# A change to a kernel

A Trainium2 kernel in raw Bass. Each change is traced through the code before it is run; then its result is given, and at the end why.

## The inputs

From the reference program:

~~~python
kernel_name = 'mk_perceiver_d1_seqx_r2_a6c956'
~~~

The reference program's inputs, by name, type and shape:

~~~text
x: float32 [8, 64, 512]
ctx_1024: float32 [8, 1601, 512]
L0_xattn_Wq: float32 [512, 512]
L0_xattn_bq: float32 [512]
L0_xattn_Wk: float32 [512, 512]
L0_xattn_bk: float32 [512]
L0_xattn_Wv: float32 [512, 512]
L0_xattn_bv: float32 [512]
L0_xattn_ln_gamma: float32 [512]
L0_xattn_ln_beta: float32 [512]
L0_attn_q_weight: float32 [512, 16, 32]
L0_attn_v_weight: float32 [512, 16, 32]
L0_attn_out_w: float32 [512, 512]
L0_attn_out_b: float32 [512]
L0_ffn_w_q: float32 [512, 512]
L0_ffn_w_k: float32 [512, 512]
L0_ffn_w_gate: float32 [512, 64]
L0_ffn_value_experts: float32 [8, 8, 512, 64]
L0_ffn_output_experts: float32 [8, 8, 64, 512]
~~~

## The kernel

This version passes the check below. Parts that the changes do not touch are left out, as marked.

~~~python
from contextlib import ExitStack
from math import sqrt
import concourse.bass as bass
from concourse import mybir
F32 = mybir.dt.float32
F32R = mybir.dt.float32r
BF16 = mybir.dt.bfloat16
ALU = mybir.AluOpType
ACT = mybir.ActivationFunctionType
AX_X = mybir.AxisListType.X
P = 128
MASKED = -1e30
LN_EPS = 1e-5
def perceiver_block(nc, a, out):
    B, S, D = a["x"].shape
    T = a["ctx_1024"].shape[1]
    N = B * S
    KC = D // P
    NT = N // P
# ... lines 20 to 22 left out
    NSLOT = CH * ROWS + 1
    H1 = 16
    D1 = D // H1
    H2 = 8
    D2 = D // H2
    NE = 8
    NG = S // 16
    INV1 = 1.0 / sqrt(D1)
    SCALE2 = float(D2) ** -0.5
    NADD = NSLOT - 1
    SUMMED = [ROWS * c + ROWS - 1 for c in range(CH)] + [NADD]
    assert (N, D, KC, NT, CH, NG) == (512, 512, 4, 4, 3, 4) and 0 < REM < P
    with ExitStack() as ctx:
        def sb(name, shape, dt=F32):
            return ctx.enter_context(nc.sbuf_tensor(name, shape, dt))
        def sem(name):
            return ctx.enter_context(nc.semaphore(name))
        raw = sb("raw", [P, NSLOT, D])
        hi = sb("hi", [P, NSLOT, D], F32R)
        lo = sb("lo", [P, NSLOT, D], F32R)
        xres = sb("xres", [P, NT, D])
        xn = sb("xn", [P, NT, D])
        qT = sb("qT", [P, KC, N])
        g32 = sb("g32", [P, KC, D])
        mb = sb("mb", [P, KC, D])
        wk = sb("wk", [P, KC, D])
        kv = sb("kv", [P, B, D])
        sx = sb("sx", [P, B, D])
        wvh = sb("wvh", [P, KC, D], F32R)
        wvl = sb("wvl", [P, KC, D], F32R)
# ... lines 53 to 59 stand in the diff
        identb = sb("identb", [P, P], BF16)
        headmask = sb("headmask", [P, P])
        samepos = sb("samepos", [P, P])
        sqb = sb("sqb", [P, NG, H1])
# ... lines 64 to 70 stand in the diff
        mv = sb("mv", [P, NT, 2])
        vareps = sb("vareps", [P, NT])
        rstd = sb("rstd", [P, NT])
        negmax = sb("negmax", [P, 2, 4])
        rz = sb("rz", [P, 2, 4])
# ... lines 76 to 86 stand in the diff
        wg_lo = lo[:, 8, :].rearrange("p (k n) -> p k n", n=P)
        sxf = sx[:, :, :].rearrange("p b d -> p (b d)")
        vv = sxf[:, 0:NG * H1 * (D1 + 1)].rearrange("p (g h e) -> p g h e", g=NG, h=H1)
# ... lines 90 to 97 left out
        gmax = sb("gmax", [P, NT * H2])
        acc = ctx.enter_context(nc.psum_tensor("acc", [P, 3, 512], F32))
        mir = ctx.enter_context(nc.psum_tensor("mir", [P, 3, 512], F32))
        bank = [acc[:, n, :] for n in range(3)] + [mir[:, n, :] for n in range(3)] + [
# ... lines 102 to 108 stand in the diff
        s_stats, s_aggr, s_var, s_rstd, s_norm = (
            [sem(f"{s}{n}") for n in range(4)] for s in ("s_stats", "s_aggr", "s_var", "s_rstd", "s_norm"))
        xT_mm, xT_hi, xT_lo = sem("xT_mm"), sem("xT_hi"), sem("xT_lo")
# ... lines 112 to 122 stand in the diff
        d_mm, d_exp, d_kept, sqb_mm, sqb_done, sv_mm, sv_rz, sv_done = (
            sem(s) for s in ("d_mm", "d_exp", "d_kept", "sqb_mm", "sqb_done", "sv_mm", "sv_rz", "sv_done"))
        lg_mm, mx_done, nm_done, e_done, eT_mm, eT_done, pv_mm, rz_done, pv_done = (
            sem(s) for s in ("lg_mm", "mx_done", "nm_done", "e_done", "eT_mm", "eT_done", "pv_mm", "rz_done", "pv_done"))
# ... lines 127 to 133 left out
        W_Q1, W_OUT, W_Q2, W_K2, W_VE, W_OE = 0, 1, 2, 3, 4, 4 + NE
        w_fixed = [a["qw"], a["owT"], a["wq2"], a["wk2"]]
        def blocks(w):
            return w.rearrange("(k p) n -> p k n", p=P)
        def half(h):
            return slice(4 * h, 4 * h + 4)
# ... lines 140 to 143 left out
        def last_block(t):
            return t[:, 15 * P:16 * P]
# ... lines 146 to 152 stand in the diff
            pe.matmul(dst, wh, xh, start=first, stop=False)
            pe.matmul(dst, wh, xl, start=False, stop=False)
            return pe.matmul(dst, wl, xh, start=False, stop=last)
        @block.sync
        def _(sp):
# ... lines 158 to 173 left out
            def next_ctx(b, c):
                sp.wait_ge(ctx_sum, b * NADD + (SUMMED[c] - NADD))
                load_ctx(b, c)
            next_ctx(1, 0)
# ... lines 178 to 209 stand in the diff
            sp.wait_ge(w_lo, 3)
            sp.dma_start(raw[:, half(0), :], blocks(a["wq2"])).then_inc(ld_w[0], 16)
            sp.wait_ge(w_lo, 4)
            sp.dma_start(raw[:, half(1), :], blocks(a["wk2"])).then_inc(ld_w[1], 16)
# ... lines 214 to 230 left out
        def _(pool):
            pool.memset(ident[:, :], 0.0).then_inc(consts, 1)
            pool.memset(identb[:, :], 0.0).then_inc(consts, 1)
            pool.memset(headmask[:, :], 1.0).then_inc(consts, 1)
# ... lines 235 to 240 stand in the diff
            for e in range(NE):
                pool.memset(tie4[:, :, e], float(NE - e)).then_inc(consts, 1)
            pool.wait_ge(consts, 8 + NE)
            for m in (ident, identb):
# ... lines 245 to 252 left out
            def rstd_of(n, i):
                pool.wait_ge(s_var[n], i + 1)
                pool.tensor_tensor(rstd[:, i:i + 1], vareps[:, i:i + 1], expo[:, 0:1], ALU.pow).then_inc(s_rstd[n], 1)
# ... lines 256 to 273 left out
            def masks():
# ... lines 275 to 289 left out
                pool.affine_select(out=cz[:, :, 0, :], in_=cz[:, :, 0, :], compare_op=ALU.is_ge, fill=MASKED, base=S - 1,
                                   pattern=[[0, 4], [0, S]], channel_multiplier=-1).then_inc(bfconst, 1)
            sums(0, True)
# ... lines 293 to 325 stand in the diff
            pool.wait_ge(sv_mm, H1 // 2)
            pool.memset(vals[:, :, :, :], 0.0).then_inc(v_zero, 1)
            pool.wait_ge(v_zero, 1)
            pool.memset(vals[:, :, :, D2:D2 + 1], 1.0).then_inc(v_zero, 1)
            def add_values(e):
                for i in range(NT):
                    pool.wait_ge(v_gated, e * NT + i + 1)
                    v = vals[:, i, :, 0:D2]
                    pool.tensor_tensor(v, v, tmp[:, i % 2, :].rearrange("p (h k) -> p h k", k=D2), ALU.add).then_inc(v_added, 1)
            with pool.Fori(0, NE) as e:
                add_values(e)
        @block.scalar
# ... lines 338 to 344 stand in the diff
                act.wait_ge(ld_ctx[c], b * 16 + 16)
                if not first:
                    act.wait_ge(gram_mm, b * 4 + c - 3)
                act.activation(hi[0:k, r, :], raw[0:k, r, :], ACT.Copy).then_inc(ctx_hi, 1)
            def cross_rows(b, first):
                act.wait_ge(gram_mm, b * 4 + 4)
                if not first:
                    act.wait_ge(mir_mm, b)
# ... lines 353 to 358 stand in the diff
                    act.wait_ge(gt_mm, b)
                act.activation(upper(g32f, 5 * P), acc[:, :, 0:3 * P], ACT.Copy).then_inc(g_up, 1)
                act.activation(last_block(g32f), acc[:, 2, 3 * P:4 * P], ACT.Copy).then_inc(g_up, 1)
            def gh_high(b, first):
                if first:
                    act.wait_ge(q_mm, KC)
                else:
                    act.wait_ge(m_mm, b * 4)
                    act.wait_ge(gl_done, b * 3)
                act.wait_ge(g_add, b * 5 + 5)
                act.wait_ge(gt_mm, b + 1)
                act.activation(lower(ghf), mir[:, 0:2, :].rearrange("p m n -> p (m n)")[:, 0:6 * P].rearrange("p (m n) -> p m n", m=3),
# ... lines 371 to 378 stand in the diff
                ctx_high(0, c, True)
            act.wait_ge(ld_wq, 16)
            act.activation(wvh[:, :, :], mb[:, :, :], ACT.Copy).then_inc(w_hi, 1)
            xT_high(0)
# ... lines 383 to 388 left out
            with act.Fori(1, B - 1) as b:
# ... lines 390 to 393 left out
                m_copy(b - 1)
                gh_high(b, False)
# ... lines 396 to 421 stand in the diff
            act.wait_ge(sqb_mm, 1)
            act.activation(sqb[:, :, :], bank[4][:, 0:NG * H1].rearrange("p (g h) -> p g h", h=H1), ACT.Copy,
                           scale=-INV1).then_inc(sqb_done, 1)
            act.wait_ge(sqb_done, 1)
            def nearness(h):
                act.wait_ge(d_mm, h // 2 + 1)
                if h >= 8:
                    act.wait_ge(sv_mm, h // 2 - 3)
                for g in range(NG):
                    cols = slice(g * P, (g + 1) * P)
# ... lines 432 to 487 left out
        def _(pe):
            def value_query_products():
                pe.wait_ge(ld_qv, 32)
                pe.wait_ge(q_done, KC)
                for c in range(KC):
                    for k in range(KC):
                        cols = slice(c * P, (c + 1) * P)
                        mm = pe.matmul(bank[7][:, cols], kv[:, k, cols], kv[:, 4 + k, cols], start=(k == 0), stop=(k == KC - 1))
                mm.then_inc(c_mm, 1)
            def transposes(n):
                for i in range(NT):
                    pe.wait_ge(s_norm[(None, 2, 3)[n]], i + 1)
                    for k in range(KC):
                        mm = pe.transpose(bank[k][:, i * P:(i + 1) * P], xn[:, i, k * P:(k + 1) * P], ident[:, :])
                        if i == NT - 1:
                            mm.then_inc(xT_mm, 1)
# ... lines 504 to 513 left out
            def first_queries(part):
# ... lines 515 to 517 left out
                for c in (2 * part, 2 * part + 1):
                    if part:
                        pe.wait_ge(q_done, c - 1)
                    for k in range(KC):
                        cols = slice(c * P, (c + 1) * P)
                        mm = three(pe, bank[6 + c % 2][:, :], wvh[:, k, cols], wvl[:, k, cols], gh[:, k, :], gl[:, k, :],
                                   k == 0, k == KC - 1)
                    mm.then_inc(q_mm, 1)
            def project(wh, wl, banks, n):
# ... lines 527 to 533 stand in the diff
                    mm.then_inc(q_mm, 1)
            def gram(b, first):
                for c in range(CH + 1):
                    if first and c >= 2:
                        first_transposes(c - 2)
                    r, kk = chunk(c)
                    pe.wait_ge(ctx_lo, b * 4 + c + 1)
                    for t in range(r.start, r.stop):
                        start, stop = t == 0, t == NSLOT - 1
                        if start and not first:
                            pe.wait_ge(g_add, b * 5)
                        block = [slice(m * P, (m + 1) * P) for m in range(KC)]
                        hb = hi[0:kk, t, :].rearrange("p (j n) -> p j n", n=P)
                        lb = lo[0:kk, t, :].rearrange("p (j n) -> p j n", n=P)
                        w = hi[0:kk, t, block[0]]
                        pe.matmul(acc[:, 0, 0:3 * P], w, hb[:, 0:3, :], start=start, stop=False, skip_group_check=True)
                        pe.matmul(acc[:, 0, P:3 * P], w, lb[:, 1:3, :], start=False, stop=stop, skip_group_check=True)
                        pe.matmul(mir[:, 2, 0:2 * P], w, lb[:, 0:4:3, :], start=start, stop=stop, skip_group_check=True)
                        w = hi[0:kk, t, block[1]]
                        pe.matmul(acc[:, 1, 0:3 * P], w, hb[:, 1:4, :], start=start, stop=False, skip_group_check=True)
                        pe.matmul(acc[:, 1, P:3 * P], w, lb[:, 2:4, :], start=False, stop=stop, skip_group_check=True)
                        pe.matmul(mir[:, 2, 2 * P:4 * P], w, lb[:, 0:2, :], start=False, stop=stop, skip_group_check=True)
                        w = hi[0:kk, t, block[2]]
                        pe.matmul(acc[:, 2, 0:2 * P], w, hb[:, 2:4, :], start=start, stop=stop, skip_group_check=True)
                        if start and not first:
                            pe.wait_ge(gl_done, b * 3 - 2)
                        pe.matmul(mir[:, 0, :], w, lb, start=start, stop=stop, skip_group_check=True)
                        w = hi[0:kk, t, block[3]]
                        pe.matmul(acc[:, 2, 2 * P:4 * P], w, hb[:, 0:4:3, :], start=False, stop=stop, skip_group_check=True)
                        mm = pe.matmul(mir[:, 1, :], w, lb, start=start, stop=stop, skip_group_check=True)
                    mm.then_inc(gram_mm, 1)
            def mirror(b):
                pe.wait_ge(cr_act, b * 2 + 2)
                pe.wait_ge(cr_dve, b + 1)
                c2, c3 = cross[:, 0, :], cross[:, 1, :]
                blk = lambda row, n: row[:, n * P:(n + 1) * P]
                c01 = cross[:, 2, :]
                for m, row in enumerate(((blk(c01, 0), blk(c01, 2), blk(c2, 0)),
                                         (blk(c01, 3), blk(c2, 1), blk(c3, 1)),
                                         (blk(c2, 2), blk(c3, 2), blk(c01, 1), blk(c3, 3)))):
                    for n, src in enumerate(row):
                        mm = pe.transpose(mir[:, m, n * P:(n + 1) * P], src, ident[:, :])
                mm.then_inc(mir_mm, 1)
            def g_transposes(b):
                pe.wait_ge(g_add, b * 5 + 5)
# ... lines 579 to 611 stand in the diff
            first_queries(1)
            value_query_products()
# ... lines 614 to 667 stand in the diff
                    mm = pe.matmul(bank[g][:, c * P:(c + 1) * P], qT[:, c, g * P:(g + 1) * P], cb[:, c, :], start=True, stop=True)
                mm.then_inc(vv_mm, 1)
            for c in range(KC):
                pe.wait_ge(qq_done, c + 1)
                for g in range(NG):
                    mm = pe.matmul(bank[4][:, g * H1 + 4 * c:g * H1 + 4 * c + 4], xn[:, c, g * P:(g + 1) * P],
                                   headmask[:, :].rearrange("p (h d) -> p h d", d=D1)[:, :, 0], start=True, stop=True)
            mm.then_inc(sqb_mm, 1)
            def distances(p):
                heads = (2 * p, 2 * p + 1)
                c = p // 2
                if p == 0:
                    pe.wait_ge(vv_done, NG)
                if p % 2 == 0:
                    pe.wait_ge(qq_lo, c + 1)
                if p >= 2:
                    pe.wait_ge(d_exp, 8 * (p - 1))
                for h in heads:
                    j = slice(D1 * (h % 4), D1 * (h % 4) + D1)
                    pe.matmul(bank[h % 4][:, :], neghalf[j, :], wvh[j, c, :], start=True, stop=False)
                for h in heads:
                    j = slice(D1 * (h % 4), D1 * (h % 4) + D1)
                    pe.matmul(bank[h % 4][:, :], neghalf[j, :], wvl[j, c, :], start=False, stop=False)
                for g in range(NG):
                    cols = slice(g * P, (g + 1) * P)
# ... lines 693 to 734 left out
            for i in range(NT):
                for k in range(KC):
# ... lines 737 to 739 left out
                    rows = slice(i * P, (i + 1) * P)
# ... lines 741 to 759 left out
            def logits_2(u):
# ... lines 761 to 768 left out
                for n in range(4):
                    h = 2 * n + hh
                    j, c, rows = slice(D2 * (h % 2), D2 * (h % 2) + D2), h // 2, slice(i * P, (i + 1) * P)
# ... lines 772 to 778 left out
            def value_products(e, slot, first):
                pe.wait_ge(w_lo, e + 7)
                for i in range(NT):
# ... lines 782 to 785 left out
                    for k in range(KC):
                        rows = slice(i * P, (i + 1) * P)
# ... lines 788 to 810 left out
            def output_products(e, slot, bh, bl, first, last, between=lambda: None):
                pe.wait_ge(w_lo, e + (7 + NE))
                for i in range(NT):
                    if i == 2:
                        between()
                    for k in range(KC):
                        if i == 0:
                            pe.wait_ge(oT_lo, e * 4 + k + 1)
                        rows = slice(i * P, (i + 1) * P)
# ... lines 820 to 835 left out
        def _(dve):
# ... lines 837 to 843 left out
            def norm_back(n, i):
                src = xn if n == 1 else xres
                dve.wait_ge(s_rstd[n], i + 1)
                dve.tensor_scalar(xn[:, i, :], src[:, i, :], mv[:, i, 0:1], rstd[:, i:i + 1],
# ... lines 848 to 854 stand in the diff
                dve.tensor_scalar(qT[:, k, :], bank[6 + k % 2][:, :], bq[:, k:k + 1], INV1, ALU.add, ALU.mult).then_inc(q_done, 1)
            def ctx_low(b, c):
# ... lines 857 to 880 left out
            def gl_low(b):
                dve.wait_ge(gh_done, b * 3 + 1)
                dve.tensor_tensor(lower(glf), mir[:, 0:2, :].rearrange("p m n -> p (m n)")[:, 0:6 * P].rearrange("p (m n) -> p m n", m=3),
                                  lower(ghf).bitcast(F32), ALU.subtract).then_inc(gl_done, 1)
                dve.wait_ge(g_add, b * 5 + 5)
                dve.wait_ge(gh_done, b * 3 + 3)
                dve.tensor_tensor(upper(glf, 5 * P), upper(g32f, 5 * P), upper(ghf, 5 * P).bitcast(F32), ALU.subtract).then_inc(gl_done, 1)
# ... lines 888 to 894 stand in the diff
            ctx_low(0, 0)
            ctx_low(0, 1)
# ... lines 897 to 919 left out
            dve.wait_ge(consts, 12 + NE)
# ... lines 921 to 926 stand in the diff
                cross_copy(b, False)
                ctx_low(b + 1, 0)
                sum_copy(b)
                g_sums(b, False)
                gl_low(b)
# ... lines 932 to 994 stand in the diff
            for g in range(NG):
                dve.wait_ge(vv_mm, g + 1)
                dve.tensor_copy(vv[:, g, :, 0:D1], bank[g][:, :].rearrange("p (h e) -> p h e", e=D1)).then_inc(vv_done, 1)
            w_low(W_OUT, 1)
            def keep_near(h):
                dve.wait_ge(d_exp, 4 * (h + 1))
                dve.wait_ge(bfconst, 2 * (P // 16) - 1)
                e = kv[:, h % 8, :].rearrange("p (g n) -> p g n", n=P)
                dve.scalar_tensor_tensor(out=e, in0=e, scalar=1.0, in1=samepos[:, :].unsqueeze(1).broadcast_to([P, NG, P]),
                                         op0=ALU.min, op1=ALU.mult).then_inc(d_kept, 1)
# ... lines 1005 to 1156 left out
    D = x.shape[-1]
# ... lines 1158 to 1179 left out
~~~

## The check

Each version is built for the chip and then run in the instruction-level simulator with its race detector on. The run must end, and the outputs must be finite and agree with the reference within bounds. A version can fail by a data race, a semaphore race, a deadlock, NaN or inf, wrong values, a read of memory that it has not written, or a refusal by the build. The simulator fills memory that was never written with NaN and refuses most reads of bytes that still belong to an earlier tile.

## Change 1, to the kernel above

~~~diff
--- before.py
+++ after.py
@@ -53,7 +53,6 @@
         gh = sb("gh", [P, KC, D], F32R)
         gl = sb("gl", [P, KC, D], F32R)
         par = sb("par", [P, 3, D])
-        bv8 = sb("bv8", [B, D])
         psum_tmp = sb("psum_tmp", [P, D])
         bq = sb("bq", [P, KC])
         ident = sb("ident", [P, P])
@@ -64,7 +63,13 @@
         causal = sb("causal", [P, 4 * P], BF16)
         neghalf = sb("neghalf", [P, P], F32R)
         cb = sb("cb", [P, KC, P])
-        scol = sb("scol", [P, KC, B])
+        scol = sb("scol", [P, KC, 4 * B])
+        scol_h = sb("scol_h", [P, KC, 4 * B], F32R)
+        scol_l = sb("scol_l", [P, KC, 4 * B], F32R)
+        halves = sb("halves", [P, 48])
+        hm4 = sb("hm4", [64, 4])
+        which = sb("which", [64, 16])
+        batch_of = sb("batch_of", [64, B])
         ones = sb("ones", [P, 1])
         expo = sb("expo", [P, NT])
         stats = sb("stats", [P, NT, 6])
@@ -76,11 +81,9 @@
         gamma, beta, out_b = par[:, 0, :], par[:, 1, :], par[:, 2, :]
         cross = par
         g32f, ghf, glf = (t[:, :, :].rearrange("p k n -> p (k n)") for t in (g32, gh, gl))
-        a2 = sx[0:2, :, :]
-        b2 = raw[0:2, 4:12, :]
+        left, right, srow = raw[0:64, 12, :], raw[0:64, 11, :], raw[:, 10, :]
         wv_raw = sx[:, 4:8, :]
-        rk = raw[0:B, 12, :]
-        rv = psum_tmp[0:B, :]
+        z = sx[:, 0:4, :]
         tmp = raw[:, 9:11, :]
         wg_raw = raw[:, 8, :].rearrange("p (k n) -> p k n", n=P)
         wg_hi = hi[:, 8, :].rearrange("p (k n) -> p k n", n=P)
@@ -102,7 +105,7 @@
             ctx.enter_context(nc.psum_tensor(f"bank{n}", [P, 512], F32)) for n in (6, 7)]
         ld_x, ld_qv, ld_wq, ld_wv, ld_wk, ld_par = (sem(s) for s in ("ld_x", "ld_qv", "ld_wq", "ld_wv", "ld_wk", "ld_par"))
         ld_ctx = [sem(f"ld_ctx{c}") for c in range(CH + 1)]
-        ld_wv2, ld_rows, ld_bvrow, ld_wg = (sem(s) for s in ("ld_wv2", "ld_rows", "ld_bvrow", "ld_wg"))
+        ld_bk, ld_bv, ld_wg = (sem(s) for s in ("ld_bk", "ld_bv", "ld_wg"))
         ld_w = [sem("ld_w0"), sem("ld_w1")]
         consts, bfconst = sem("consts"), sem("bfconst")
         c_mm, c_done, ld_bq = sem("c_mm"), sem("c_done"), sem("ld_bq")
@@ -112,11 +115,13 @@
         w_hi, w_lo = sem("w_hi"), sem("w_lo")
         q_mm, q_done = sem("q_mm"), sem("q_done")
         ctx_hi, ctx_lo, ctx_sum, sum_out = (sem(s) for s in ("ctx_hi", "ctx_lo", "ctx_sum", "sum_out"))
-        gram_mm, cr_act, cr_dve, g_up, mir_mm, g_add, gt_mm, gh_done, gl_done, ld_bv8 = (
-            sem(s) for s in ("gram_mm", "cr_act", "cr_dve", "g_up", "mir_mm", "g_add", "gt_mm", "gh_done", "gl_done", "ld_bv8"))
+        gram_mm, cr_act, cr_dve, g_up, mir_mm, g_add, gt_mm, gh_done, gl_done = (
+            sem(s) for s in ("gram_mm", "cr_act", "cr_dve", "g_up", "mir_mm", "g_add", "gt_mm", "gh_done", "gl_done"))
         m_mm, m_done, kv_mm, kv_done = (sem(s) for s in ("m_mm", "m_done", "kv_mm", "kv_done"))
-        s_mm, s_done, r_mm, rk_done, rv_done, r2_mm, r2_tmp, r2_even, r2_done = (
-            sem(s) for s in ("s_mm", "s_done", "r_mm", "rk_done", "rv_done", "r2_mm", "r2_tmp", "r2_even", "r2_done"))
+        half_ones, s_mm, srow_done, sT_mm, s_done, sl_done, r_mm, pick_done = (
+            sem(s) for s in ("half_ones", "s_mm", "srow_done", "sT_mm", "s_done", "sl_done", "r_mm", "pick_done"))
+        bk_near, rk_near, rv_sum, right_near, rb_done, r2_mm, r2_done = (
+            sem(s) for s in ("bk_near", "rk_near", "rv_sum", "right_near", "rb_done", "r2_mm", "r2_done"))
         att_mm, y_done, xb_done, z_done, x1_done, ob_done = (
             sem(s) for s in ("att_mm", "y_done", "xb_done", "z_done", "x1_done", "ob_done"))
         qq_done, qq_hi, qq_lo, vv_mm, vv_done, vv_one = (sem(s) for s in ("qq_done", "qq_hi", "qq_lo", "vv_mm", "vv_done", "vv_one"))
@@ -146,7 +151,19 @@
         def lower(t):
             return t[:, P:16 * P].rearrange("p (m n) -> p m n", m=3)[:, :, 2 * P:4 * P]
         def xT_bank(n, k):
-            return k if n else 6 + k % 2
+            return (6 + k % 2, (1, 2, 4, 5)[k], k)[n]
+        def q1_bank(c):
+            return bank[(3, 0, 6, 7)[c]]
+        def att_bank(i):
+            return bank[(5, 0, 3, 7)[i]]
+        def right_of(b):
+            return raw[0:64, 4 + b, :] if b < B - 1 else psum_tmp[0:64, :]
+        def by_tile(t):
+            return t.rearrange("p (c j d) -> p c j d", j=4, d=D1)
+        def near4(rows):
+            return hm4[rows, :].unsqueeze(1).unsqueeze(3).broadcast_to([rows.stop - rows.start, KC, 4, D1])
+        def pair(n):
+            return slice(2 * P * n, 2 * P * n + 2 * P)
         def near_out(p):
             return bank[4 + p % 4][:, 0:2 * NG * (D1 + 1)]
         def three(pe, dst, wh, wl, xh, xl, first, last):
@@ -178,32 +195,21 @@
             sp.dma_start(wv_raw, blocks(a["WvT"])).then_inc(ld_wv, 16)
             next_ctx(1, 1)
             sp.dma_start(wk[:, :, :], blocks(a["WkT"])).then_inc(ld_wk, 16)
-            sp.dma_start(bv8[:, :], a["bv"].rearrange("(o d) -> o d", o=1).broadcast_to([B, D])).then_inc(ld_bv8, 16)
             next_ctx(1, 2)
             next_ctx(1, 3)
             with sp.Fori(2, B) as b:
                 for c in range(CH + 1):
                     next_ctx(b, c)
+            sp.wait_ge(ctx_lo, 4 * B)
+            sp.wait_ge(ctx_sum, NADD * B)
+            sp.dma_start(left[0:32, :], a["bk"].rearrange("(o d) -> o d", o=1).broadcast_to([32, D])).then_inc(ld_bk, 16)
+            sp.dma_start(right, a["bv"].rearrange("(o d) -> o d", o=1).broadcast_to([64, D])).then_inc(ld_bv, 16)
+            sp.dma_start(raw[:, half(0), :], blocks(a["qw"])).then_inc(ld_w[0], 16)
             sp.wait_ge(mir_mm, B)
             sp.wait_ge(g_add, 5 * B)
             for t, name in ((gamma, "gamma"), (beta, "beta"), (out_b, "out_b")):
                 sp.dma_start(t, a[name].rearrange("(o d) -> o d", o=1).broadcast_to([P, D])).then_inc(ld_par, 16)
-            sp.wait_ge(gh_done, 3 * B)
-            sp.wait_ge(gl_done, 3 * B)
-            sp.wait_ge(gt_mm, B)
-            sp.dma_start(g32[:, :, :], blocks(a["WvT"])).then_inc(ld_wv2, 16)
-            sp.wait_ge(ctx_lo, 4 * B)
-            sp.wait_ge(ctx_sum, NADD * B)
-            row = lambda name: a[name].rearrange("(o d) -> o d", o=1).unsqueeze(1).broadcast_to([1, B, D])
-            sp.dma_start(b2[0:1, :, :], row("bv")).then_inc(ld_bvrow, 16)
-            sp.dma_start(raw[:, half(0), :], blocks(a["qw"])).then_inc(ld_w[0], 16)
-            sp.wait_ge(s_mm, 1)
-            sp.dma_start(a2[1:2, :, :], row("bk")).then_inc(ld_rows, 16)
-            sp.wait_ge(rk_done, 1)
-            sp.dma_start(a2[0:1, :, :], rk).then_inc(ld_rows, 16)
-            sp.wait_ge(rv_done, 1)
-            sp.dma_start(b2[1:2, :, :], rv).then_inc(ld_rows, 16)
-            sp.wait_ge(r2_mm, B)
+            sp.wait_ge(kv_mm, B)
             sp.dma_start(raw[:, half(1), :], blocks(a["owT"])).then_inc(ld_w[1], 16)
             sp.wait_ge(wg_hi_done, 1)
             sp.dma_start(wg_raw[:, :, 0:H2 * NE], blocks(a["wg"])).then_inc(ld_wg, 16)
@@ -235,6 +241,9 @@
             pool.memset(samepos[:, :], 0.0).then_inc(consts, 1)
             pool.memset(causal[:, :], 0.0).then_inc(consts, 1)
             pool.memset(ones[:, :], 1.0).then_inc(consts, 1)
+            pool.memset(halves[:, :], 0.0).then_inc(half_ones, 1)
+            pool.wait_ge(half_ones, 1)
+            pool.memset(halves[:, 16:32], 1.0).then_inc(half_ones, 1)
             pool.memset(expo[:, :], -0.5).then_inc(consts, 1)
             pool.memset(neghalf[:, :].bitcast(F32), -0.5).then_inc(consts, 1)
             tie4 = tie[:, :].rearrange("p (g e) -> p g e", e=NE)
@@ -293,33 +302,24 @@
             masks()
             with pool.Fori(1, B) as b:
                 sums(b, False)
-            def mask_heads(b):
-                pool.wait_ge(r2_tmp, b + 1)
-                kvb = kv[:, b, :].rearrange("p (k n) -> p k n", n=P)
-                pool.tensor_tensor(kvb, kvb, headmask[:, :].unsqueeze(1).broadcast_to([P, KC, P]), ALU.mult).then_inc(r2_even, 1)
             pool.wait_ge(s_norm[0], NT)
             pool.wait_ge(ld_par, 48)
             for i in range(NT):
                 pool.tensor_tensor(xres[:, i, :], xres[:, i, :], beta[:, :], ALU.add).then_inc(xb_done, 1)
-            mask_heads(0)
-            mask_heads(2)
             rstd_of(1, 0)
-            mask_heads(4)
+            rstd_of(1, 1)
             rstd_of(2, 0)
-            rstd_of(1, 1)
-            mask_heads(6)
             rstd_of(1, 2)
             rstd_of(2, 1)
+            rstd_of(2, 2)
             rstd_of(1, 3)
-            rstd_of(2, 2)
             rstd_of(2, 3)
             for i in range(NT):
                 pool.wait_ge(s_norm[2], i + 1)
                 pool.tensor_tensor(xres[:, i, :], xres[:, i, :], out_b[:, :], ALU.add).then_inc(ob_done, 1)
-            pool.wait_ge(r2_mm, B)
+            pool.wait_ge(kv_mm, B)
             pool.memset(vv[:, :, :, D1:D1 + 1], 1.0).then_inc(vv_one, 1)
-            pool.wait_ge(r2_mm, B)
-            pool.wait_ge(ld_rows, 48)
+            pool.wait_ge(kv_mm, B)
             pool.memset(wg_raw[:, :, H2 * NE:P], 0.0).then_inc(wg_hi_done, 1)
             for i in range(NT):
                 rstd_of(3, i)
@@ -338,7 +338,7 @@
         def _(act):
             def xT_high(n):
                 for k in range(KC):
-                    act.wait_ge(xT_mm, KC * n + k + 1)
+                    act.wait_ge(xT_mm, KC * (n + n // 2) + k + 1)
                     act.activation(gh[:, k, :], bank[xT_bank(n, k)][:, :], ACT.Copy).then_inc(xT_hi, 1)
             def ctx_high(b, c, first):
                 r, k = chunk(c)
@@ -353,6 +353,9 @@
                     act.wait_ge(g_add, b * 5)
                 for m in range(2):
                     act.activation(cross[:, m, :], bank[3 + m][:, :], ACT.Copy).then_inc(cr_act, 1)
+                if isinstance(b, int) and b == B - 1:
+                    act.wait_ge(s_mm, 1)
+                    act.activation(srow, bank[7][:, :], ACT.Copy).then_inc(srow_done, 1)
                 if not first:
                     act.wait_ge(gh_done, b * 3)
                     act.wait_ge(gl_done, b * 3)
@@ -371,8 +374,8 @@
                                ACT.Copy).then_inc(gh_done, 1)
                 act.activation(upper(ghf, 5 * P), upper(g32f, 5 * P), ACT.Copy).then_inc(gh_done, 1)
                 act.activation(last_block(ghf), last_block(g32f), ACT.Copy).then_inc(gh_done, 1)
-            def m_copy(b):
-                for m in range(KC):
+            def m_copy(b, ms=range(KC)):
+                for m in ms:
                     act.wait_ge(m_mm, b * 4 + m + 1)
                     act.activation(mb[:, m, :], bank[6 + m % 2][:, :], ACT.Copy).then_inc(m_done, 1)
             for c in range(4):
@@ -396,26 +399,41 @@
             for c in range(1, 4):
                 ctx_high(B - 1, c, False)
             cross_rows(B - 1, False)
-            m_copy(B - 2)
+            m_copy(B - 2, (0,))
+            act.wait_ge(sT_mm, 1)
+            act.activation(scol[:, :, :].rearrange("p k (b r) -> p k b r", r=4),
+                           bank[7][:, :].rearrange("p (k b r) -> p k b r", k=KC, b=B)[:, :, :, 0:4], ACT.Copy).then_inc(s_done, 1)
+            act.wait_ge(s_done, 1)
+            act.activation(scol_h[:, :, :], scol[:, :, :], ACT.Copy).then_inc(s_done, 1)
+            m_copy(B - 2, (1, 2))
+            def right_part(b):
+                act.wait_ge(right_near, 1)
+                act.activation(right_of(b), right, ACT.Copy, scale=batch_of[:, b:b + 1]).then_inc(rb_done, 1)
+            for b in range(4):
+                right_part(b)
+            m_copy(B - 2, (3,))
             gh_high(B - 1, False)
-            act.wait_ge(s_mm, 1)
-            act.activation(scol[:, :, :], bank[0][:, 0:KC * B].rearrange("p (k b) -> p k b", b=B), ACT.Copy).then_inc(s_done, 1)
-            m_copy(B - 1)
-            act.wait_ge(r_mm, 1)
-            act.activation(rk, bank[1][0:B, :], ACT.Copy).then_inc(rk_done, 1)
+            for b in range(4, B):
+                right_part(b)
             def w_high(n, slot, count):
                 act.wait_ge(ld_w[slot], 16 * count)
                 act.activation(hi[:, half(slot), :], raw[:, half(slot), :], ACT.Copy).then_inc(w_hi, 1)
             w_high(W_Q1, 0, 1)
+            m_copy(B - 1)
+            def xT_pair_high(n, h):
+                for k in range(KC):
+                    act.wait_ge(xT_mm, KC + KC * h + k + 1)
+                    act.activation(gh[:, k, pair(h)], bank[xT_bank(n, k)][:, pair(h)], ACT.Copy).then_inc(xT_hi, 1)
+            xT_pair_high(1, 0)
+            xT_pair_high(1, 1)
             w_high(W_OUT, 1, 1)
-            xT_high(1)
             def regroup(t):
                 return t.rearrange("p (g t q) -> p t g q", t=P // 16, q=16)
             for k in range(KC):
                 act.wait_ge(q_mm, KC + k + 1)
-                act.activation(regroup(qT[:, k, :]), bank[4 + k][:, :].rearrange("p (t g q) -> p t g q", g=NG, q=16),
+                act.activation(regroup(qT[:, k, :]), q1_bank(k)[:, :].rearrange("p (t g q) -> p t g q", g=NG, q=16),
                                ACT.Copy).then_inc(q_done, 1)
-                act.activation(regroup(xn[:, k, :]), bank[4 + k][:, :].rearrange("p (t g q) -> p t g q", g=NG, q=16),
+                act.activation(regroup(xn[:, k, :]), q1_bank(k)[:, :].rearrange("p (t g q) -> p t g q", g=NG, q=16),
                                ACT.Square).then_inc(qq_done, 1)
                 act.wait_ge(qq_done, k + 1)
                 act.activation(wvh[:, k, :], xn[:, k, :], ACT.Copy).then_inc(qq_hi, 1)
@@ -527,7 +545,7 @@
                 for c in range(KC):
                     for k in range(KC):
                         if c == 0:
-                            pe.wait_ge(xT_lo, KC * n + k + 1)
+                            pe.wait_ge(xT_lo, KC * (n + n // 2) + k + 1)
                         cols = slice(c * P, (c + 1) * P)
                         mm = three(pe, bank[banks + c][:, :], wh[:, k, cols], wl[:, k, cols],
                                    gh[:, k, :], gl[:, k, :], k == 0, k == KC - 1)
@@ -579,33 +597,44 @@
                 for n, (row, col) in enumerate(((3, 0), (0, 1), (0, 2), (1, 2), (1, 3), (2, 3))):
                     mm = pe.transpose(mir[:, n // 4, (n % 4) * P:(n % 4 + 1) * P], g32[:, row, col * P:(col + 1) * P], ident[:, :])
                 mm.then_inc(gt_mm, 1)
-            def kv_of(b, first, halfway, between):
-                pe.wait_ge(gl_done, b * 3 + 3)
-                if first:
+            def m_part(b, m, first):
+                if first and m == 0:
                     pe.wait_ge(w_lo, 2)
                     pe.wait_ge(q_done, KC)
                     pe.wait_ge(ld_wk, 16)
-                for m in range(KC):
-                    if m == 2:
-                        halfway()
-                    if first and m == 1:
-                        pe.wait_ge(c_done, 1)
-                    if not first and m == 0:
-                        pe.wait_ge(kv_done, b)
-                    if not (first and m < 2):
-                        pe.wait_ge(m_done, b * 4 + m - 1)
+                if m == 0:
+                    pe.wait_ge(gl_done, b * 3 + 3)
+                if first and m == 1:
+                    pe.wait_ge(c_done, 1)
+                if not first and m == 0:
+                    pe.wait_ge(kv_done, b)
+                if not (first and m < 2):
+                    pe.wait_ge(m_done, b * 4 + m - 1)
+                for k in range(KC):
+                    rows = slice(m * P, (m + 1) * P)
+                    mm = three(pe, bank[6 + m % 2][:, :], gh[:, k, rows], gl[:, k, rows], wvh[:, k, :], wvl[:, k, :],
+                               k == 0, k == KC - 1)
+                mm.then_inc(m_mm, 1)
+            def kv_part(b):
+                pe.wait_ge(m_done, b * 4 + 4)
+                last = isinstance(b, int) and b == B - 1
+                if last:
+                    pe.wait_ge(rb_done, B)
+                for c in range(KC):
+                    cols = slice(c * P, (c + 1) * P)
                     for k in range(KC):
-                        rows = slice(m * P, (m + 1) * P)
-                        mm = three(pe, bank[6 + m % 2][:, :], gh[:, k, rows], gl[:, k, rows], wvh[:, k, :], wvl[:, k, :],
-                                   k == 0, k == KC - 1)
-                    mm.then_inc(m_mm, 1)
+                        mm = pe.matmul(bank[6][:, cols], wk[:, k, cols], mb[:, k, cols], start=(k == 0), stop=(k == KC - 1 and not last))
+                    if last:
+                        mm = pe.matmul(bank[6][:, cols], left[:, cols], right_of(b)[:, cols], start=False, stop=True)
+                mm.then_inc(kv_mm, 1)
+            def kv_of(b, first, halfway, between):
+                m_part(b, 0, first)
+                m_part(b, 1, first)
+                halfway()
+                m_part(b, 2, first)
+                m_part(b, 3, first)
                 between()
-                pe.wait_ge(m_done, b * 4 + 4)
-                for c in range(KC):
-                    for k in range(KC):
-                        cols = slice(c * P, (c + 1) * P)
-                        mm = pe.matmul(bank[6][:, cols], wk[:, k, cols], mb[:, k, cols], start=(k == 0), stop=(k == KC - 1))
-                mm.then_inc(kv_mm, 1)
+                kv_part(b)
             gram(0, True)
             first_queries(0)
             mirror(0)
@@ -614,54 +643,112 @@
             g_transposes(0)
             gram(1, False)
             kv_of(0, True, lambda: mirror(1), lambda: g_transposes(1))
-            with pe.Fori(2, B) as b:
+            with pe.Fori(2, B - 1) as b:
                 gram(b, False)
                 kv_of(b - 1, False, lambda: mirror(b), lambda: g_transposes(b))
-            pe.wait_ge(sum_out, B)
-            for b in range(B):
+            gram(B - 1, False)
+            def row_sums():
+                pe.wait_ge(half_ones, 2)
+                pe.wait_ge(sum_out, B)
+                pe.wait_ge(m_done, 4 * (B - 2))
+                for odd in range(2):
+                    for j in range(4):
+                        mm = pe.matmul(bank[7][32 * j:32 * j + 32, :], halves[:, 16 - 16 * odd:48 - 16 * odd], sx[:, 2 * j + odd, :],
+                                       start=(odd == 0), stop=(odd == 1))
+                mm.then_inc(s_mm, 1)
+            def turn_sums():
+                pe.wait_ge(srow_done, 1)
                 for k in range(KC):
-                    mm = pe.matmul(bank[0][:, k * B + b:k * B + b + 1], sx[:, b, k * P:(k + 1) * P], ones[:, :], start=True, stop=True)
-            mm.then_inc(s_mm, 1)
-            pe.wait_ge(s_done, 1)
-            def sum_rows(n, w):
+                    mm = pe.transpose(bank[7][:, k * P:(k + 1) * P], srow[:, k * P:(k + 1) * P], ident[:, :])
+                mm.then_inc(sT_mm, 1)
+            def sum_rows():
+                pe.wait_ge(g_up, 2 * B)
+                pe.wait_ge(sl_done, 1)
                 for k in range(KC):
-                    mm = pe.matmul(bank[n][0:B, :], scol[:, k, :], w[:, k, :], start=(k == 0), stop=(k == KC - 1))
+                    pe.matmul(bank[0][32:64, :], scol[:, k, :], wk[:, k, :], start=(k == 0), stop=(k == KC - 1))
+                    mm = three(pe, bank[0][0:32, :], scol_h[:, k, :], scol_l[:, k, :], wvh[:, k, :], wvl[:, k, :],
+                               k == 0, k == KC - 1)
                 mm.then_inc(r_mm, 1)
-            def v_rows():
-                pe.wait_ge(ld_wv2, 16)
-                sum_rows(2, g32)
-            sum_rows(1, wk)
-            kv_of(B - 1, False, lambda: None, v_rows)
             def rank2(b):
                 if b == 0:
-                    pe.wait_ge(ld_rows, 48)
-                    pe.wait_ge(ld_bvrow, 16)
+                    pe.wait_ge(bk_near, 1)
+                    pe.wait_ge(rk_near, 1)
+                pe.wait_ge(rb_done, b + 1)
                 if b >= 2:
-                    pe.wait_ge(r2_tmp, b - 1)
+                    pe.wait_ge(r2_done, b - 1)
                 for c in range(KC):
                     cols = slice(c * P, (c + 1) * P)
-                    mm = pe.matmul(bank[3 + b % 2][:, cols], a2[:, b, cols], b2[:, b, cols], start=True, stop=True)
+                    mm = pe.matmul(bank[1 + b % 2][:, cols], left[:, cols], right_of(b)[:, cols], start=True, stop=True)
                 mm.then_inc(r2_mm, 1)
             def attend(i):
+                if i == 0:
+                    pe.wait_ge(mir_mm, B)
+                    pe.wait_ge(g_add, 5 * B)
                 if i == 1:
+                    pe.wait_ge(rk_near, 1)
+                    pe.wait_ge(right_near, 1)
+                if i == 2:
+                    pe.wait_ge(gl_done, 3 * B - 2)
+                pe.wait_ge(r2_done, min(2 * i + 2, B - 1))
+                if i == NT - 1:
                     pe.wait_ge(kv_done, B)
-                pe.wait_ge(r2_even, i + 1)
-                pe.wait_ge(r2_done, i + 1)
-                for b in (2 * i, 2 * i + 1):
-                    for c in range(KC):
+                for c in range(KC):
+                    for b in (2 * i, 2 * i + 1):
                         cols = slice(c * P, (c + 1) * P)
                         p0 = S * (b % 2)
-                        mm = pe.matmul(bank[(5, 6, 7, 4)[i]][p0:p0 + S, cols], qT[:, c, b * S:(b + 1) * S], kv[:, b, cols],
+                        mm = pe.matmul(att_bank(i)[p0:p0 + S, cols], qT[:, c, b * S:(b + 1) * S], kv[:, b, cols],
                                        start=True, stop=True)
                 mm.then_inc(att_mm, 1)
-            for b in range(B):
-                rank2(b)
-                if b >= 3 and b % 2:
-                    attend((b - 3) // 2)
+            row_sums()
+            m_part(B - 2, 0, False)
+            turn_sums()
+            mirror(B - 1)
+            pe.wait_ge(s_done, 1)
+            m_part(B - 2, 1, False)
+            sum_rows()
+            m_part(B - 2, 2, False)
+            m_part(B - 2, 3, False)
+            g_transposes(B - 1)
+            kv_part(B - 2)
+            rank2(0)
+            rank2(1)
+            rank2(2)
+            attend(0)
+            rank2(3)
+            rank2(4)
+            attend(1)
+            rank2(5)
+            rank2(6)
+            attend(2)
+            kv_of(B - 1, False, lambda: None, lambda: None)
             attend(NT - 1)
-            transposes(1)
+            def transposes_1(i):
+                pe.wait_ge(s_norm[2], i + 1)
+                for k in range(KC):
+                    mm = pe.transpose(bank[xT_bank(1, k)][:, i * P:(i + 1) * P], xn[:, i, k * P:(k + 1) * P], ident[:, :])
+                    if i % 2:
+                        mm.then_inc(xT_mm, 1)
+            def project_1(n):
+                for c in range(KC):
+                    if n == 0:
+                        pe.wait_ge(y_done, (3, 2, 0, 4)[c])
+                    for k in range(KC):
+                        if c == 0:
+                            pe.wait_ge(xT_lo, KC + KC * n + k + 1)
+                        cols = slice(c * P, (c + 1) * P)
+                        mm = three(pe, q1_bank(c)[:, pair(n)], hi[:, k, cols], lo[:, k, cols], gh[:, k, pair(n)], gl[:, k, pair(n)],
+                                   k == 0, k == KC - 1)
+                    if n:
+                        mm.then_inc(q_mm, 1)
+            pe.wait_ge(r2_done, B - 1)
+            pe.wait_ge(gl_done, 3 * B)
+            transposes_1(0)
+            transposes_1(1)
+            transposes_1(2)
             pe.wait_ge(w_lo, 3)
-            project(hi[:, half(0), :], lo[:, half(0), :], 4, 1)
+            project_1(0)
+            transposes_1(3)
+            project_1(1)
             for g in range(NG):
                 for c in range(KC):
                     pe.wait_ge(q_done, KC + c + 1)
@@ -848,7 +935,7 @@
                                   ALU.subtract, ALU.mult).then_inc(s_norm[n], 1)
             def xT_low(n):
                 for k in range(KC):
-                    dve.wait_ge(xT_hi, KC * n + k + 1)
+                    dve.wait_ge(xT_hi, KC * (n + n // 2) + k + 1)
                     dve.tensor_tensor(gl[:, k, :], bank[xT_bank(n, k)][:, :], gh[:, k, :].bitcast(F32), ALU.subtract).then_inc(xT_lo, 1)
             def query_copy(k):
                 dve.wait_ge(q_mm, k + 1)
@@ -888,7 +975,8 @@
                 dve.tensor_tensor(last_block(glf), last_block(g32f), last_block(ghf).bitcast(F32), ALU.subtract).then_inc(gl_done, 1)
             def kv_copy(b):
                 dve.wait_ge(kv_mm, b + 1)
-                dve.tensor_copy(kv[:, b, :], bank[6][:, :]).then_inc(kv_done, 1)
+                dve.tensor_tensor(kv[:, b, :].rearrange("p (k n) -> p k n", n=P), bank[6][:, :].rearrange("p (k n) -> p k n", n=P),
+                                  headmask[:, :].unsqueeze(1).broadcast_to([P, KC, P]), ALU.mult).then_inc(kv_done, 1)
             def sum_copy(b):
                 dve.wait_ge(ctx_sum, b * NADD + NADD)
                 dve.tensor_scalar(sx[:, b, :], psum_tmp[:, :], 1.0, None, ALU.mult).then_inc(sum_out, 1)
@@ -921,6 +1009,11 @@
             dve.scalar_tensor_tensor(out=cb[:, :, :], in0=bank[7][:, :].rearrange("p (k n) -> p k n", n=P), scalar=INV1,
                                      in1=headmask[:, :].unsqueeze(1).broadcast_to([P, KC, P]),
                                      op0=ALU.mult, op1=ALU.mult).then_inc(c_done, 1)
+            sub = ident[0:64, 0:64]
+            dve.tensor_reduce(hm4[:, :], sub.rearrange("p (n j) -> p j n", j=4), AX_X, ALU.add).then_inc(pick_done, 1)
+            dve.tensor_reduce(which[:, :], sub.rearrange("p (n j) -> p n j", j=4), AX_X, ALU.add).then_inc(pick_done, 1)
+            dve.wait_ge(pick_done, 2)
+            dve.tensor_tensor(batch_of[:, :], which[:, 0:B], which[:, B:2 * B], ALU.add).then_inc(pick_done, 1)
             with dve.Fori(1, B - 1) as b:
                 for c in range(1, 4):
                     ctx_low(b, c)
@@ -932,63 +1025,78 @@
                 kv_copy(b - 1)
             for c in range(1, 4):
                 ctx_low(B - 1, c)
+            sum_copy(B - 1)
             cross_copy(B - 1, False)
-            sum_copy(B - 1)
             g_sums(B - 1, False)
+            dve.wait_ge(s_done, 2)
+            dve.tensor_tensor(scol_l[:, :, :], scol[:, :, :], scol_h[:, :, :].bitcast(F32), ALU.subtract).then_inc(sl_done, 1)
+            dve.wait_ge(ld_bk, 16)
+            top, low = slice(0, 32), slice(32, 64)
+            dve.tensor_tensor(by_tile(left[top, :]), by_tile(left[top, :]), near4(top), ALU.mult).then_inc(bk_near, 1)
+            dve.wait_ge(r_mm, 1)
+            dve.wait_ge(ld_bv, 16)
+            dve.scalar_tensor_tensor(out=right[top, :], in0=right[top, :], scalar=float(T), in1=bank[0][top, :],
+                                     op0=ALU.mult, op1=ALU.add).then_inc(rv_sum, 1)
+            dve.tensor_tensor(by_tile(left[low, :]), by_tile(bank[0][low, :]), near4(low), ALU.mult).then_inc(rk_near, 1)
+            dve.wait_ge(rv_sum, 1)
+            dve.wait_ge(pick_done, 3)
+            dve.tensor_tensor(by_tile(right), by_tile(right), near4(slice(0, 64)), ALU.mult).then_inc(right_near, 1)
             gl_low(B - 1)
             kv_copy(B - 2)
-            dve.wait_ge(ld_bv8, 16)
-            dve.wait_ge(r_mm, 2)
-            dve.scalar_tensor_tensor(out=rv, in0=bv8[:, :], scalar=float(T), in1=bank[2][0:B, :],
-                                     op0=ALU.mult, op1=ALU.add).then_inc(rv_done, 1)
             def w_low(n, slot):
                 dve.wait_ge(w_hi, n + 3)
                 dve.tensor_tensor(lo[:, half(slot), :], raw[:, half(slot), :], hi[:, half(slot), :].bitcast(F32),
                                   ALU.subtract).then_inc(w_lo, 1)
-            w_low(W_Q1, 0)
-            kv_copy(B - 1)
             def rank2_add(b):
                 dve.wait_ge(r2_mm, b + 1)
                 dve.wait_ge(kv_done, b + 1)
-                dve.tensor_tensor(kv[:, b, :], kv[:, b, :], bank[3 + b % 2][:, :], ALU.add).then_inc(r2_tmp, 1)
-                if b % 2:
-                    dve.wait_ge(r2_tmp, b + 1)
-                    kvb = kv[:, b, :].rearrange("p (k n) -> p k n", n=P)
-                    dve.tensor_tensor(kvb, kvb, headmask[:, :].unsqueeze(1).broadcast_to([P, KC, P]), ALU.mult).then_inc(r2_done, 1)
+                dve.tensor_tensor(kv[:, b, :], kv[:, b, :], bank[1 + b % 2][:, :], ALU.add).then_inc(r2_done, 1)
             def part1_out(i):
                 dve.wait_ge(s_norm[0], i + 1)
                 dve.wait_ge(att_mm, i + 1)
-                dve.tensor_tensor(xn[:, i, :], xn[:, i, :], bank[(5, 6, 7, 4)[i]][:, :], ALU.add).then_inc(y_done, 1)
+                dve.tensor_tensor(xn[:, i, :], xn[:, i, :], att_bank(i)[:, :], ALU.add).then_inc(y_done, 1)
                 dve.wait_ge(y_done, i + 1)
                 norm_front(1, i)
+                dve.wait_ge(s_aggr[1], i + 1)
+                if i == 0:
+                    dve.wait_ge(ld_par, 48)
+                dve.scalar_tensor_tensor(out=z[:, i, :], in0=xn[:, i, :], scalar=mv[:, i, 0:1], in1=gamma[:, :],
+                                         op0=ALU.subtract, op1=ALU.mult).then_inc(z_done, 1)
             def part1_residual(i):
-                norm_back(1, i)
-                dve.wait_ge(s_norm[1], i + 1)
-                dve.tensor_tensor(mb[:, i, :], xn[:, i, :], gamma[:, :], ALU.mult).then_inc(z_done, 1)
+                dve.wait_ge(s_rstd[1], i + 1)
                 dve.wait_ge(z_done, i + 1)
                 dve.wait_ge(xb_done, i + 1)
-                dve.tensor_tensor(xres[:, i, :], xres[:, i, :], mb[:, i, :], ALU.add).then_inc(x1_done, 1)
+                dve.scalar_tensor_tensor(out=xres[:, i, :], in0=z[:, i, :], scalar=rstd[:, i:i + 1], in1=xres[:, i, :],
+                                         op0=ALU.mult, op1=ALU.add).then_inc(x1_done, 1)
                 dve.wait_ge(x1_done, i + 1)
                 norm_front(2, i)
+            def xT_pair_low(n, h, ks):
+                for k in ks:
+                    dve.wait_ge(xT_hi, KC + KC * h + k + 1)
+                    dve.tensor_tensor(gl[:, k, pair(h)], bank[xT_bank(n, k)][:, pair(h)], gh[:, k, pair(h)].bitcast(F32),
+                                      ALU.subtract).then_inc(xT_lo, 1)
             for b in range(4):
                 rank2_add(b)
             part1_out(0)
-            for b in range(4, 6):
-                rank2_add(b)
+            rank2_add(4)
+            rank2_add(5)
+            part1_out(1)
+            rank2_add(6)
             part1_residual(0)
-            part1_out(1)
-            for b in range(6, B):
-                rank2_add(b)
+            part1_out(2)
+            w_low(W_Q1, 0)
+            part1_residual(1)
             norm_back(2, 0)
-            part1_out(2)
-            part1_residual(1)
+            part1_residual(2)
+            norm_back(2, 1)
+            kv_copy(B - 1)
+            norm_back(2, 2)
             part1_out(3)
-            norm_back(2, 1)
-            part1_residual(2)
+            xT_pair_low(1, 0, (0, 1))
             part1_residual(3)
-            norm_back(2, 2)
+            xT_pair_low(1, 0, (2, 3))
             norm_back(2, 3)
-            xT_low(1)
+            xT_pair_low(1, 1, range(KC))
             for k in range(KC):
                 dve.wait_ge(qq_hi, k + 1)
                 dve.tensor_tensor(wvl[:, k, :], xn[:, k, :], wvh[:, k, :].bitcast(F32), ALU.subtract).then_inc(qq_lo, 1)
~~~

### Trace

1. Hunks in order.
   - Buffers: `bv8` goes. `scol` grows to [P,4,32]. `scol_h`, `scol_l`, `halves`, `hm4`, `which` and `batch_of` arrive.
   - Views: `left`, `right` and `srow` are raw slots 12, 11 and 10; `z` is sx 0:4.
   - Semaphores: 13 go and 17 arrive.
   - Bank maps: `xT_bank(1,k)` = 1,2,4,5; `q1_bank` = 3,0,6,7; `att_bank` = 5,0,3,7.
   - SP: `bk` and `bv` go to raw 12 and 11; the owT load waits on `kv_mm` B.
   - Pool: `halves` memsets; `mask_heads` removed; rstd order changed.
   - ACT: `srow`, `scol`, `right_part`, paired xT copies, q copies from `q1_bank`.
   - PE: `kv_of` split; row sums; `rank2` for 7 batches; `attend`, `transposes_1`, `project_1`.
   - DVE: head pickers, `near4` products, masked `kv_copy`, fused residual.

2. Space: 2048 B of `bv8` go. Added are 384 (`scol`), 1024 (`scol_h`, `scol_l`), 192, 16, 64 and 32, so 1712 B. The total shrinks.

3. Algebra of the bias term. `halves[:, 16:48]` puts ones in local columns 0..15 and `halves[:, 0:32]` in 16..31, so bank 7 row p holds the sums of batch p//16. After the transposes, `[:, :, :, 0:4]` leaves four copies per batch, so index 4b+j. `hm4[p,j]` is 1 for p%4 == j, and `batch_of[p,b]` is 1 for p//4 equal to b or 8+b. Rows 0..31 give bk times (rv + T·bv), and rows 32..63 give rk times bv. These are the right cross terms.

4. Are the borrowed raw slots free? `srow` is written after `s_mm`, which PE raises after `sum_out` B, and `gram_mm` 4B implies every `ctx_lo`. `right_of(6)` is also slot 10, but ACT writes it after `act.wait_ge(sT_mm, 1)`, so the transposes have read `srow`. Slots 4..7 are reloaded only after `sp.wait_ge(kv_mm, B)`, behind every `rank2`. Those are ordered.

5. Does Pool's ones-memset in `vv` (columns 0..2111 of sx) hit `z`? Its own wait is only `kv_mm` B, before `part1_out(3)` writes `z[:,3]`. Earlier on Pool, though, the `ob_done` loop waits `s_norm[2]` 4, which follows `part1_residual(3)` on DVE. That loop closes it.

6. Deadlock around the last batch, B = 8. PE: gram(7), `row_sums` (`m_done` 24, `sum_out` 8), m_part(6,0), `turn_sums`, mirror(7). ACT holds g_up behind `s_mm`, which needs only DVE's `sum_copy(7)`, now placed before `cross_copy(7)`. `sum_rows` needs `g_up` 16 and `sl_done`; DVE reaches the latter after g_sums(7), which needs `mir_mm` 8, already issued by PE. `right_part` needs `right_near`, which needs `r_mm`; PE gives it before m_part(6,2). rank2(2) needs `r2_done` 1, rank2(6) needs 5, and attend(2) needs 6; DVE's order meets each in turn. No cycle appears.

7. Counts for xT: n=0 gives 4, the pairs give 8 and 12, and n=2 waits from `KC * (2 + 1)` = 12. They agree. `q_mm` rises only for `project_1(1)`, to 5..8, matching ACT's `KC + k + 1`.

8. Banks of `attend`. Bank 5 waits `g_add` 40, bank 0 waits `rk_near` and `right_near`, bank 3 waits `gl_done` 22, and bank 7 waits `kv_done` 8. `project_1(0)` waits `y_done` 3 for bank 3, 2 for bank 0 and 4 for bank 7; bank 6 is behind `kv_done` 8. Each has its reader's count.

9. Paired transposes. After `transposes_1(1)` raises `xT_mm`, ACT reads columns 0:256 of banks 1, 2, 4 and 5. PE may at the same time run `transposes_1(2)` into columns 256:384 of those banks; its only wait is `s_norm[2]` 3. The bytes are disjoint, yet the Trainium skill's page on PSUM says two engines in one bank and quadrant at once raise a collision even at disjoint columns. Nothing printed orders the two, so this collision is possible, depending on timing.

10. Next come the readers of `q1_bank`. ACT runs k = 0..3: it waits `q_mm` 5+k, copies `q1_bank(k)` to qT (raising `q_done` to 5+k), squares the same bank into xn, waits `qq_done`, and copies to wvh. So k=0 reads bank 3, k=1 bank 0, k=2 bank 6, k=3 bank 7.

11. PE follows `project_1(1)` directly with `for g in range(NG): for c in range(KC): pe.wait_ge(q_done, KC + c + 1)` and `pe.matmul(bank[g][:, c * P:(c + 1) * P], qT[:, c, ...], cb[:, c, :], start=True, stop=True)`. First trip, g=0, c=0: the wait is `q_done` >= 5, then columns 0:128 of bank 0 are overwritten. Has ACT read bank 0? That is its k=1 copy, which raises `q_done` to 6. At 5 only bank 3 has been copied. The old banks were `bank[4 + k]`, disjoint from `bank[g]` 0..3, so the staged wait sufficed for them.

12. Could another wait order this? `q_mm` 6 was raised before this loop, so it holds neither side back. The `y_done` waits belong to earlier contents. At c=1 PE waits `q_done` 6, which covers ACT's qT read but not its `Square` read of bank 0. ACT, after `q_done` 5, still has a Square, a wait and a wvh copy to do before it touches bank 0. So PE's write and ACT's two reads of bank 0 columns 0:128 are unordered, and the likely timing puts the write first.

13. Remaining trips: g=1 and g=2 write banks 1 and 2, whose xT readers are covered by `xT_lo` 12, waited for in `project_1(1)`. g=3 writes bank 3 after `q_done` 8; ACT's Square of bank 3 precedes that through its own `qq_done` wait. Only bank 0 is exposed.

14. Ranking: the bank 0 overwrite is unordered on every schedule and involves the same bytes, so a race detector should report it. Wrong query projections for tile 1 would follow from the same cause. The step 9 collision comes earlier in the program but depends on overlap; it falls in the same class. A data race is the forecast.

Verdict before the run: it fails with a data race (chance of passing: 4 in 100).

### Result

The version failed with a data race.

~~~text
PsumBankConflict: PSUM bank conflict (core 0): Activation READ(acc) and the earlier PE WRITE(acc) both use PSUM bank 1, partitions 0-31, and nothing orders them: the earlier instruction is PE instruction #1861 and engine Activation is only synchronized with PE instructions through #1857.
Prior Instruction I-2189 :  PE Matmult wait:S[s_norm2]>=3 out=[dt.float32@acc_set+768:[[1536, 128], [1, 128]]] in=[dt.float32@ident_set:[[128, 128], [1, 128]], dt.float32@xn_set+1024:[[2048, 128], [1, 128]]] start_tensor_calc=True stop_tensor_calc=True is_transpose=True tile_size=(128, 128) tile_position=(0, 0) 
Current Instruction I-670 : ACT Activation wait:S[xT_mm]>=5 out=[dt.float32r@gh_set:[[2048, 128], [1, 256]]] in=[dt.float32@acc_set+512:[[1536, 128], [1, 256]], 0, 1, 0] func=ActivationFunctionType.Copy  update:S[xT_hi]++1
~~~

## Trying a fix

Step 9 found this: `transposes_1(2)`, waiting only `s_norm2` >= 3, writes acc+768, bank 1, while ACT behind `xT_mm` >= 5 reads acc+512. Its two readers' completion must precede it; `project_1(0)` already supplies `xT_lo` 8. Steps 11 and 12 need `qq_done` 2 for bank 0.

~~~diff
--- before.py
+++ after.py
@@ -745,9 +745,10 @@
             transposes_1(0)
             transposes_1(1)
-            transposes_1(2)
             pe.wait_ge(w_lo, 3)
             project_1(0)
+            transposes_1(2)
             transposes_1(3)
             project_1(1)
+            pe.wait_ge(qq_done, 2)
             for g in range(NG):
                 for c in range(KC):
~~~

Before `transposes_1(2)` PE now has `xT_lo` 8, so ACT and DVE have left columns 0:256 of banks 1, 2, 4 and 5. `qq_done` 2 puts ACT's copy and Square of bank 0 before its overwrite. Nothing up to `xT_lo` 8 needs the third tile's transposes, so no cycle appears. All counts and the space stay as they were. The remaining risk is a later fault, such as a wrong value, that the race hid. Chance of passing: 80 in 100.

The patched version passed the check.

The pass confirms that both waits fit without a deadlock and that no further fault shows; the patched version was not run on a chip. The patch cures the reported fault by real order. It gives up the overlap of `transposes_1(2)` with the first pair's copies. A wait for `xT_lo` 8 directly before that call would serve too. No run tested `qq_done` 2 alone, so its need rests on the code.

## Why change 1 failed

PSUM is guarded by bank and quadrant, not by bytes, as the Trainium skill's PSUM page says. Before the change `xT_mm` rose only with the last tile's transposes, so no transpose was left to write a bank being copied. A chip would be harmed whenever the two accesses overlap: the page reports `PSUM_COLLISION`, with colliding readers mostly getting wrong data.

The trace in hindsight. Step 9 decided it: it names the reported pair exactly.

Step 14 put the bank 0 overwrite first and said the step 9 collision "depends on overlap". False for the check: the message objects because "nothing orders them", and that pair comes earlier in the program.

Step 1's "13 go and 17 arrive" is false. By name, 8 semaphores go and 12 arrive.

The bank 0 fault of steps 11 and 12 holds by the code, since `q_done` 5 covers only bank 3, but the failing run stopped before showing it. The patched version closes it with `qq_done` 2. Its pass also bears out, in the simulator, the deadlock and slot checks of steps 4 to 6, which the failing run had left open beyond its stop.

To carry over. When a whole-tile PSUM pass is split into column pairs so that transposes overlap copies, check that the write of the next columns and the reads of the earlier columns in the same bank and quadrant are ordered, one way or the other; disjoint columns do not protect them.
